# Reworked weight ternarisation prologue: split weight loads, work shared between GpSimd, ScalarE and VectorE, shared scratch storage, and early input transposes alternating between two PSUM banks

A Trainium2 kernel in raw Bass, reviewed for correctness before it was run.

## The reference

~~~python
import numpy as np
import jax
import jax.numpy as jnp
def _softmax(x, axis=-1):
    return jax.nn.softmax(x, axis=axis)
def _gelu(x):
    return jax.nn.gelu(x, approximate=True)
def _silu(x):
    return jax.nn.silu(x)
def _sigmoid(x):
    return jax.nn.sigmoid(x)
def _layernorm(x, axis=-1, eps=1e-5):
    m = jnp.mean(x, axis=axis, keepdims=True)
    v = jnp.var(x, axis=axis, keepdims=True)
    return (x - m) / jnp.sqrt(v + eps)
def _scatter_add(tgt, idx, src, axis=0):
    return tgt.at[idx].add(src)
def _segment_sum(src, seg, n):
    return jax.ops.segment_sum(src, seg, n)
kernel_name = 'mk_conv_preact_d1_conv_nhwc256_26b083'
def setup_inputs(seed: int = 0):
    np.random.seed(seed)
    _w = jnp.asarray
    def _rec_inputs():
        import jax
        import jax.numpy as jnp
        _gk = jax.random.key(seed)
        x = -0.0003957 + 1 * jax.random.normal(jax.random.fold_in(_gk, 1), (16, 56, 56, 256), jnp.float32)
        return x
    x = _rec_inputs()
    def _L0_conv_setup():
        import jax, jax.numpy as jnp
        import numpy as np
        def _threshold(w):
            return 0.7 * jnp.mean(jnp.abs(w))
        def _compute_alpha(w):
            t = _threshold(w)
            kept = jnp.where(w > t, w, 0.0) + jnp.where(w < -t, w, 0.0)
            kept_abs = jnp.abs(kept)
            n = jnp.sum((kept_abs > 0).astype(w.dtype))
            return jnp.sum(kept_abs) / n
        def _ternary(w):
            t = _threshold(w)
            return jnp.sign(jnp.sign(w + t) + jnp.sign(w - t))
        key = jax.random.key(seed)
        k1, k2 = jax.random.split(key)
        x = jax.random.normal(k1, (16, 56, 56, 256), dtype=jnp.float32)
        W = jax.random.normal(k2, (3, 3, 256, 256), dtype=jnp.float32) * 0.02
        b = jnp.zeros((256,), dtype=jnp.float32)
        return {'x': x, 'W': W, 'b': b}
    _L0_conv_all = _L0_conv_setup()
    _L0_conv_in = {k: v for k, v in _L0_conv_all.items() if k in ('W', 'b', )}
    del _L0_conv_all
    return {
        "x": x,
        "L0_conv_W": _L0_conv_in["W"],
        "L0_conv_b": _L0_conv_in["b"],
    }
def reference(x, L0_conv_W, L0_conv_b):
    import jax
    import jax.numpy as jnp
    def _L0_conv_ref(x, W, b):
        import jax, jax.numpy as jnp
        import numpy as np
        def _threshold(w):
            return 0.7 * jnp.mean(jnp.abs(w))
        def _compute_alpha(w):
            t = _threshold(w)
            kept = jnp.where(w > t, w, 0.0) + jnp.where(w < -t, w, 0.0)
            kept_abs = jnp.abs(kept)
            n = jnp.sum((kept_abs > 0).astype(w.dtype))
            return jnp.sum(kept_abs) / n
        def _ternary(w):
            t = _threshold(w)
            return jnp.sign(jnp.sign(w + t) + jnp.sign(w - t))
        alpha = _compute_alpha(W)
        w_q = alpha * _ternary(W)
        y = jax.lax.conv_general_dilated(x, w_q, window_strides=(1, 1), padding='SAME', dimension_numbers=('NHWC', 'HWIO', 'NHWC'))
        return jax.nn.relu(y + b)
    def _gn(v, G=32, eps=1e-5):
        B_, H_, W_, C_ = v.shape
        g = v.reshape(B_, H_, W_, G, C_ // G)
        m = jnp.mean(g, axis=(1, 2, 4), keepdims=True)
        s = jnp.var(g, axis=(1, 2, 4), keepdims=True)
        return ((g - m) / jnp.sqrt(s + eps)).reshape(v.shape)
    def _ln_c(v, eps=1e-6):
        m = jnp.mean(v, axis=-1, keepdims=True)
        s = jnp.var(v, axis=-1, keepdims=True)
        return (v - m) / jnp.sqrt(s + eps)
    def _ln_t(v, eps=1e-5):
        m = jnp.mean(v, axis=-1, keepdims=True)
        s = jnp.var(v, axis=-1, keepdims=True)
        return (v - m) / jnp.sqrt(s + eps)
    def _to_tokens(v):
        B_, H_, W_, C_ = v.shape
        return v.reshape(B_, H_ * W_, C_)
    def _from_tokens(t, like):
        return t.reshape(like.shape)
    x = x + _L0_conv_ref(_gn(x), L0_conv_W, L0_conv_b)
    return x
_drawn_inputs = setup_inputs
def setup_inputs(seed=0):
    import zlib
    import numpy as np
    out = dict(_drawn_inputs(seed))
    spreads = {'L0_conv_b': (0.0, 0.1)}
    factors = {}
    for name, (base, spread) in spreads.items():
        noise = np.random.default_rng([zlib.crc32(name.encode()), seed]).standard_normal(out[name].shape)
        drawn = base * np.exp(spread * noise) if base else spread * noise
        out[name] = jnp.asarray(drawn.astype(out[name].dtype))
    for name, factor in factors.items():
        out[name] = (out[name] * factor).astype(out[name].dtype)
    return out
~~~

## The kernel before

This version passed the check below.

~~~python
from contextlib import ExitStack
import concourse.bass as bass
from concourse import mybir
F32 = mybir.dt.float32
F16 = mybir.dt.float16
ALU = mybir.AluOpType
ACT = mybir.ActivationFunctionType
BATCH, ROWS, COLS, CH = 16, 56, 56, 256
KH, KW = 3, 3
P = 128
HALVES = CH // P
GROUP_CH = CH // 32
EPS = 1e-5
THRESHOLD = 0.7
SPLIT_SCALE = 128.0
QUARTERS = 4
UNITS = BATCH * QUARTERS
UROWS = ROWS // QUARTERS
PAIRS = UROWS // 2
NPOS = PAIRS * COLS
BLOCK = 2 * COLS
BLOCKS = UROWS // 2
BATCHES = ((0, 4), (4, 3))
PCOLS = COLS + 2
TROWS = 4 * PAIRS
BANK = 512
XSLOTS = 8
ZSLOTS = 4
LEAD = 5
FILTER = (1, 2, 0, 3)
FIRST_ROW = (0, 2 * PAIRS, 3 * PAIRS, 1)
ROW_STEP = (2, 1, 1, 2)
TIN_GAPS = (0, 1, 2, 3)
TOUT_GAPS = ((5, 7), (1, 3))
MEAN_GAP, VAR_GAP = 5, 7
CHAIN = 8
def build(nc, x, w, b, out):
    x_units = x.rearrange("n h w c -> (n h w) c").rearrange("(u t p) c -> u p t c", t=BLOCKS, p=BLOCK)
    out_units = out.rearrange("n h w c -> (n h w) c").rearrange("(u t p) c -> u p t c", t=BLOCKS, p=BLOCK)
    n_weights = KH * KW * CH * CH
    w_len = n_weights // P
    with ExitStack() as ctx:
        def sb(name, shape, dt=F32):
            return ctx.enter_context(nc.sbuf_tensor(name, shape, dt))
        def ps(name, shape):
            return ctx.enter_context(nc.psum_tensor(name, shape, F32))
        def sem(name):
            return ctx.enter_context(nc.semaphore(name))
        x_nat = sb("x_nat", [P, XSLOTS, BLOCKS, CH])
        xT = sb("xT", [P, 2, HALVES, ROWS + 2, COLS])
        U = sb("U", [P, HALVES, TROWS, COLS])
        Z = sb("Z", [P, ZSLOTS, 2, HALVES, TROWS, PCOLS], F16)
        Y = sb("Y", [P, 2, UROWS * COLS])
        AB = sb("AB", [P, 2, NPOS])
        m1_sb = sb("m1_sb", [P, NPOS])
        filt = sb("filt", [P, 4, KW, HALVES, CH], F16)
        ident = sb("ident", [P, P])
        ones = sb("ones", [P, P])
        group_avg = sb("group_avg", [P, P])
        bias = sb("bias", [P, HALVES])
        part_sums = sb("part_sums", [P, HALVES, QUARTERS * 2, 6])
        ch_stats = sb("ch_stats", [P, HALVES, 2])
        mean = sb("mean", [P, HALVES])
        neg2mean = sb("neg2mean", [P, HALVES])
        dev = sb("dev", [P, HALVES])
        spread = sb("spread", [P, HALVES])
        var = sb("var", [P, HALVES])
        std = sb("std", [P, HALVES])
        inv0 = sb("inv0", [P, HALVES])
        corr = sb("corr", [P, HALVES])
        scale = sb("scale", [P, HALVES])
        w_sum = sb("w_sum", [P, 1])
        thr = sb("thr", [P, 1])
        neg_thr = sb("neg_thr", [P, 1])
        kept = sb("kept", [P, 2])
        kept_all = sb("kept_all", [P, 2])
        inv_n = sb("inv_n", [P, 1])
        alpha = sb("alpha", [P, 1])
        w_raw = x_nat[:, 5:8].rearrange("p s t c -> p (s t c)")[:, 0:w_len]
        w_abs = xT[:, 1].rearrange("p h r c -> p (h r c)")[:, 0:w_len]
        w_neg = Z[:, 2].rearrange("p a h r c -> p (a h r c)")[:, 0:w_len]
        w_ter = Z[:, 3].rearrange("p a h r c -> p (a h r c)")[:, 0:w_len]
        tern = w_ter.rearrange("p (k n) -> p k n", k=KH)
        tap_sum = w_neg[:, 0:w_len // KH]
        M1 = ps("M1", [P, BANK])
        M2 = ps("M2", [P, BANK])
        M03 = ps("M03", [P, 2, 2, BANK])
        tin = ps("tin", [P, BANK])
        tout = ps("tout", [P, BANK])
        w_loaded = sem("w_loaded")
        b_loaded = sem("b_loaded")
        x_loaded = [sem(f"x_loaded{i}") for i in range(XSLOTS)]
        x_stored = sem("x_stored")
        consts_made = sem("consts_made")
        pads_made = sem("pads_made")
        w_abs_made = sem("w_abs_made")
        w_sums = sem("w_sums")
        w_step = sem("w_step")
        tin_done = sem("tin_done")
        xt_evac = sem("xt_evac")
        bn_done = sem("bn_done")
        ch_stats_ready = sem("ch_stats_ready")
        group_sums = sem("group_sums")
        spread_ready = sem("spread_ready")
        var_read = sem("var_read")
        std_made = sem("std_made")
        stat_step = sem("stat_step")
        u_made = sem("u_made")
        hi_made = sem("hi_made")
        lo_made = sem("lo_made")
        mm_done = sem("mm_done")
        m1_copied = sem("m1_copied")
        ab_made = sem("ab_made")
        y_made = sem("y_made")
        relu_made = sem("relu_made")
        tout_done = sem("tout_done")
        added = sem("added")
        block = ctx.enter_context(nc.Block())
        def present(s, inside):
            if inside:
                return True, True, True, True
            return s + LEAD < UNITS, 0 <= s + 1 < UNITS, 0 <= s < UNITS, s >= 1
        @block.sync
        def _(sp):
            sp.dma_start(w_raw.rearrange("p (k c) -> p k c", c=CH),
                         w.rearrange("a b (k p) c -> p (a b k) c", p=P)).then_inc(w_loaded, 16)
            for u in range(XSLOTS):
                if u == 5:
                    sp.wait_ge(w_step, 5)
                sp.dma_start(x_nat[0:BLOCK, u], x_units[u]).then_inc(x_loaded[u], 16)
            def store(s, slot):
                sp.wait_ge(added, 4 * s + 4)
                sp.dma_start(out_units[s], x_nat[0:BLOCK, slot]).then_inc(x_stored, 16)
                sp.wait_ge(x_stored, 16 * s + 16)
            with sp.Fori(0, UNITS // XSLOTS - 1) as k:
                for slot in range(XSLOTS):
                    store(k * XSLOTS + slot, slot)
                    sp.dma_start(x_nat[0:BLOCK, slot], x_units[k * XSLOTS + (slot + XSLOTS)]
                                 ).then_inc(x_loaded[slot], 16)
            for s in range(UNITS - XSLOTS, UNITS):
                store(s, s % XSLOTS)
        @block.gpsimd
        def _(pool):
            pool.dma_start(bias[:, :], b.rearrange("(h p) -> p h", p=P),
                           allow_slow_non_contiguous=True).then_inc(b_loaded, 16)
            pool.memset(ones[:, :], 1.0).then_inc(consts_made, 1)
            pool.memset(ident[:, :], 0.0).then_inc(consts_made, 1)
            pool.memset(group_avg[:, :], 1.0 / GROUP_CH).then_inc(consts_made, 1)
            pool.memset(Z[:, 0:2, :, :, :, 0:PCOLS:PCOLS - 1].rearrange("p s a h r c -> p (s a h r) c"),
                        0.0).then_inc(pads_made, 1)
            pool.wait_ge(consts_made, 3)
            pool.affine_select(out=ident[:, :], in_=ident[:, :], compare_op=ALU.not_equal, fill=1.0, base=0,
                               pattern=[[-1, P]], channel_multiplier=1).then_inc(consts_made, 1)
            g_view = group_avg[:, :].rearrange("p (g e) -> p g e", e=GROUP_CH)
            pool.affine_select(out=g_view, in_=g_view, compare_op=ALU.is_ge, fill=0.0, base=0,
                               pattern=[[-GROUP_CH, P // GROUP_CH], [0, GROUP_CH]],
                               channel_multiplier=1).then_inc(consts_made, 1)
            pool.wait_ge(consts_made, 5)
            pool.affine_select(out=g_view, in_=g_view, compare_op=ALU.is_ge, fill=0.0, base=GROUP_CH - 1,
                               pattern=[[GROUP_CH, P // GROUP_CH], [0, GROUP_CH]],
                               channel_multiplier=-1).then_inc(consts_made, 1)
            pool.wait_ge(w_step, 11)
            pool.memset(Z[:, 2:4, :, :, :, 0:PCOLS:PCOLS - 1].rearrange("p s a h r c -> p (s a h r) c"),
                        0.0).then_inc(pads_made, 1)
        @block.scalar
        def _(act):
            act.wait_ge(w_loaded, 16)
            act.activation(w_abs, w_raw, ACT.Abs, accum_out=w_sum[:, :]).then_inc(w_abs_made, 1)
            def evacuate(u, j, n):
                half, (first, count) = n // 2, BATCHES[n % 2]
                t, par = j % QUARTERS, j // QUARTERS % 2
                act.wait_ge(tin_done, 4 * u + n + 1)
                if t == 0 and n == 0 and not (type(u) is int and u < 2 * QUARTERS):
                    act.wait_ge(u_made, 2 * u - 2 * QUARTERS)
                if type(u) is int and u == QUARTERS and n == 0:
                    act.wait_ge(w_step, 8)
                row = 1 + UROWS * t + 2 * first
                act.activation(xT[:, par, half, row:row + 2 * count, :].rearrange("p r c -> p (r c)"),
                               tin[:, 0:count * BLOCK], ACT.Copy).then_inc(xt_evac, 1)
            def high(v, j, half):
                slot = j % ZSLOTS
                act.wait_ge(u_made, 2 * v + half + 1)
                if half == 0:
                    if type(v) is int and v < 2:
                        act.wait_ge(pads_made, 1)
                    else:
                        act.wait_ge(pads_made, 2)
                        act.wait_ge(mm_done, 8 * v - 15)
                act.activation(Z[:, slot, 0, half, :, 1:COLS + 1], U[:, half], ACT.Copy,
                               scale=scale[:, half:half + 1]).then_inc(hi_made, 1)
            def copy_m1(s, c):
                act.wait_ge(mm_done, 8 * s + 4 * c + 1)
                if not (type(s) is int and 2 * s + c < 1):
                    act.wait_ge(ab_made, 2 * s + c)
                act.activation(m1_sb[:, :], M1[:, 0:NPOS], ACT.Copy).then_inc(m1_copied, 1)
            def relu(s, c):
                act.wait_ge(y_made, 2 * s + c + 1)
                act.activation(Y[:, c], Y[:, c], ACT.Relu, bias=bias[:, c:c + 1],
                               scale=alpha[:, :]).then_inc(relu_made, 1)
            def step(s, j, inside=False):
                do_tin, do_tr, do_mm, do_end = present(s, inside)
                if do_end:
                    relu(s - 1, 1)
                if do_tr and (j + 1) % QUARTERS == 0:
                    m4 = s + 1
                    act.wait_ge(var_read, (j_image(m4) + 1) if type(s) is int else image_of(s, j + 1) + 1)
                    act.activation(std[:, :], var[:, :], ACT.Sqrt).then_inc(std_made, 1)
                if do_tin:
                    evacuate(s + LEAD, j + LEAD, 0)
                if do_mm:
                    copy_m1(s, 0)
                if do_tr:
                    high(s + 1, j + 1, 0)
                if do_tin:
                    for n in (1, 2, 3):
                        evacuate(s + LEAD, j + LEAD, n)
                if do_mm:
                    if s_is(s, 0):
                        act.wait_ge(b_loaded, 16)
                        act.wait_ge(w_step, 14)
                    relu(s, 0)
                    copy_m1(s, 1)
                if do_tr:
                    high(s + 1, j + 1, 1)
            def s_is(s, n):
                return type(s) is int and s == n
            def j_image(n):
                return n // QUARTERS
            def image_of(s, j):
                return images[0] * 2 + j // QUARTERS
            images = [None]
            for s in range(-LEAD, 1):
                step(s, s)
            with act.Fori(0, (UNITS - 8) // 8) as k:
                images[0] = k
                for j in range(1, 9):
                    step(k * 8 + j, j, True)
            for s in range(UNITS - 7, UNITS + 1):
                step(s, s)
        @block.vector
        def _(dve):
            dve.wait_ge(w_sums, 1)
            dve.tensor_scalar(thr[:, :], tout[:, 0:1], 1.0 / n_weights, THRESHOLD, ALU.mult, ALU.mult
                              ).then_inc(w_step, 1)
            dve.wait_ge(w_step, 1)
            dve.tensor_scalar(neg_thr[:, :], thr[:, :], -1.0, None, ALU.mult).then_inc(w_step, 1)
            dve.wait_ge(w_step, 2)
            dve.tensor_scalar(w_neg, w_raw, neg_thr[:, :], None, ALU.is_le).then_inc(w_step, 2)
            dve.wait_ge(w_step, 4)
            dve.scalar_tensor_tensor(w_ter, w_raw, thr[:, :], w_neg, ALU.is_ge, ALU.subtract
                                     ).then_inc(w_step, 1)
            dve.wait_ge(w_step, 5)
            flat = [filt[:, i].rearrange("p k h c -> p (k h c)") for i in range(4)]
            dve.tensor_tensor(tap_sum, tern[:, 0], tern[:, 2], ALU.add).then_inc(w_step, 1)
            dve.wait_ge(w_abs_made, 1)
            dve.scalar_tensor_tensor(w_abs, w_abs, thr[:, :], w_abs, ALU.is_gt, ALU.mult,
                                     accum_out=kept[:, 1:2]).then_inc(w_step, 1)
            dve.wait_ge(w_step, 7)
            dve.tensor_scalar(w_abs, w_abs, 0.0, None, ALU.is_gt, ALU.add, accum_out=kept[:, 0:1]
                              ).then_inc(w_step, 1)
            dve.tensor_scalar(tap_sum, tap_sum, 0.5, None, ALU.mult).then_inc(w_step, 1)
            dve.tensor_scalar(flat[0], tern[:, 0], -1.0, None, ALU.mult)
            dve.tensor_copy(flat[3], tern[:, 2])
            dve.wait_ge(w_step, 9)
            dve.scalar_tensor_tensor(flat[1], tern[:, 1], 0.5, tap_sum, ALU.mult, ALU.add).then_inc(w_step, 1)
            dve.scalar_tensor_tensor(flat[2], tern[:, 1], -0.5, tap_sum, ALU.mult, ALU.add).then_inc(w_step, 1)
            def make_alpha():
                dve.wait_ge(w_sums, 2)
                dve.tensor_copy(kept_all[:, :], tout[:, 2:4]).then_inc(w_step, 1)
                dve.wait_ge(w_step, 12)
                dve.reciprocal(inv_n[:, :], kept_all[:, 0:1]).then_inc(w_step, 1)
                dve.wait_ge(w_step, 13)
                dve.scalar_tensor_tensor(alpha[:, :], kept_all[:, 1:2], 1.0 / SPLIT_SCALE, inv_n[:, :],
                                         ALU.mult, ALU.mult).then_inc(w_step, 1)
            def partial_stats(u, j, n):
                half, (first, count) = n // 2, BATCHES[n % 2]
                t, par = j % QUARTERS, j // QUARTERS % 2
                dve.wait_ge(xt_evac, 4 * u + n + 1)
                row = 1 + UROWS * t + 2 * first
                dve.bn_stats(part_sums[:, half, 2 * t + n % 2],
                             xT[:, par, half, row:row + 2 * count, :].rearrange("p r c -> p (r c)")
                             ).then_inc(bn_done, 1)
            def channel_stats():
                for half in range(HALVES):
                    ins = dve.bn_aggr(ch_stats[:, half], part_sums[:, half].rearrange("p n k -> p (n k)"))
                ins.then_inc(ch_stats_ready, 1)
            def group_mean(m):
                at = m * CHAIN
                dve.wait_ge(group_sums, 2 * m + 1)
                dve.tensor_copy(mean[:, :], tin[:, 0:HALVES]).then_inc(stat_step, 1)
                dve.wait_ge(stat_step, at + 1)
                dve.tensor_tensor(dev[:, :], ch_stats[:, :, 0], mean[:, :], ALU.subtract).then_inc(stat_step, 1)
                dve.wait_ge(stat_step, at + 2)
                dve.tensor_tensor(spread[:, :], dev[:, :], dev[:, :], ALU.mult).then_inc(stat_step, 1)
                dve.tensor_scalar(neg2mean[:, :], mean[:, :], -2.0, None, ALU.mult)
                dve.wait_ge(stat_step, at + 3)
                dve.tensor_tensor(spread[:, :], spread[:, :], ch_stats[:, :, 1], ALU.add).then_inc(spread_ready, 1)
            def group_var(m):
                dve.wait_ge(group_sums, 2 * m + 2)
                dve.tensor_scalar(var[:, :], tin[:, 8:8 + HALVES], EPS, None, ALU.add).then_inc(var_read, 1)
            def group_scale(m, par):
                at = m * CHAIN
                for half in range(HALVES):
                    dve.tensor_scalar(xT[:, par, half, 0:ROWS + 2:ROWS + 1, :],
                                      ones[:, 0:2 * COLS].rearrange("p (r c) -> p r c", r=2),
                                      mean[:, half:half + 1], None, ALU.mult)
                dve.wait_ge(std_made, m + 1)
                dve.reciprocal(inv0[:, :], std[:, :]).then_inc(stat_step, 1)
                dve.wait_ge(stat_step, at + 4)
                dve.tensor_tensor(corr[:, :], inv0[:, :], inv0[:, :], ALU.mult).then_inc(stat_step, 1)
                dve.wait_ge(stat_step, at + 5)
                dve.tensor_tensor(corr[:, :], corr[:, :], var[:, :], ALU.mult).then_inc(stat_step, 1)
                dve.wait_ge(stat_step, at + 6)
                dve.tensor_scalar(corr[:, :], corr[:, :], -0.5 * SPLIT_SCALE, 1.5 * SPLIT_SCALE,
                                  ALU.mult, ALU.add).then_inc(stat_step, 1)
                dve.wait_ge(stat_step, at + 7)
                dve.tensor_tensor(scale[:, :], corr[:, :], inv0[:, :], ALU.mult).then_inc(stat_step, 1)
                dve.wait_ge(stat_step, at + 8)
            def transform(j, half):
                t, par = j % QUARTERS, j // QUARTERS % 2
                row = UROWS * t
                src, dst = xT[:, par, half], U[:, half]
                dve.tensor_tensor(dst[:, 0:UROWS].rearrange("p r c -> p (r c)"),
                                  src[:, row + 2:row + 2 + UROWS].rearrange("p r c -> p (r c)"),
                                  src[:, row:row + UROWS].rearrange("p r c -> p (r c)"), ALU.subtract)
                even, odd = src[:, row + 1:row + 1 + UROWS:2], src[:, row + 2:row + 2 + UROWS:2]
                dve.scalar_tensor_tensor(dst[:, UROWS:UROWS + PAIRS], even, neg2mean[:, half:half + 1], odd,
                                         ALU.add, ALU.add)
                dve.tensor_tensor(dst[:, UROWS + PAIRS:TROWS], odd, even, ALU.subtract).then_inc(u_made, 1)
            def low(v, j, half):
                slot = j % ZSLOTS
                dve.wait_ge(hi_made, 2 * v + half + 1)
                dve.scalar_tensor_tensor(Z[:, slot, 1, half, :, 1:COLS + 1], U[:, half],
                                         scale[:, half:half + 1], Z[:, slot, 0, half, :, 1:COLS + 1],
                                         ALU.mult, ALU.subtract).then_inc(lo_made, 1)
            def sum_and_difference(s, c):
                dve.wait_ge(m1_copied, 2 * s + c + 1)
                dve.wait_ge(mm_done, 8 * s + 4 * c + 2)
                dve.tensor_tensor(AB[:, 0], m1_sb[:, :], M2[:, 0:NPOS], ALU.add)
                dve.tensor_tensor(AB[:, 1], m1_sb[:, :], M2[:, 0:NPOS], ALU.subtract).then_inc(ab_made, 1)
            def join(s, c, first=False):
                dve.wait_ge(mm_done, 8 * s + 4 * c + 4)
                dve.wait_ge(ab_made, 2 * s + c + 1)
                if c == 1:
                    dve.wait_ge(tout_done, 4 * s + 1)
                elif not first:
                    dve.wait_ge(tout_done, 4 * s - 2)
                dve.tensor_tensor(Y[:, c].rearrange("p (r j c) -> p j r c", j=2, c=COLS),
                                  AB[:, :].rearrange("p j (r c) -> p j r c", c=COLS),
                                  M03[:, c, :, 0:NPOS].rearrange("p j (r c) -> p j r c", c=COLS),
                                  ALU.add).then_inc(y_made, 1)
            def add_residual(s, j, c, n):
                first, count = BATCHES[n]
                dve.wait_ge(tout_done, 4 * s + 2 * c + n + 1)
                dst = x_nat[0:BLOCK, j % XSLOTS, first:first + count, c * P:(c + 1) * P]
                dve.tensor_tensor(dst, dst, tout[0:BLOCK, 0:count * P].rearrange("p (t c) -> p t c", c=P),
                                  ALU.add).then_inc(added, 1)
            def step(s, j, image, inside=False):
                do_tin, do_tr, do_mm, do_end = present(s, inside)
                u, v = s + LEAD, s + 1
                last_quarter = do_tin and (j + LEAD) % QUARTERS == QUARTERS - 1
                if do_end:
                    join(s - 1, 1)
                    add_residual(s - 1, j - 1, 0, 1)
                if do_tr and (j + 1) % QUARTERS == 0:
                    m = image(j + 1)
                    group_var(m)
                    group_scale(m, (j + 1) // QUARTERS % 2)
                if do_tr:
                    transform(j + 1, 0)
                if do_tin:
                    partial_stats(u, j + LEAD, 0)
                if do_mm:
                    sum_and_difference(s, 0)
                if do_end:
                    add_residual(s - 1, j - 1, 1, 0)
                if do_tin:
                    partial_stats(u, j + LEAD, 1)
                if do_tr:
                    low(v, j + 1, 0)
                if do_tin:
                    partial_stats(u, j + LEAD, 2)
                if do_mm:
                    join(s, 0, first=type(s) is int and s == 0)
                if do_end:
                    add_residual(s - 1, j - 1, 1, 1)
                if do_tin:
                    partial_stats(u, j + LEAD, 3)
                if last_quarter:
                    dve.wait_ge(bn_done, 4 * u + 4)
                if do_tr:
                    transform(j + 1, 1)
                if last_quarter:
                    channel_stats()
                if do_mm:
                    sum_and_difference(s, 1)
                if last_quarter:
                    group_mean(image(j + 2))
                if do_mm:
                    add_residual(s, j, 0, 0)
                if do_tr:
                    low(v, j + 1, 1)
            for s in range(-LEAD, 1):
                if s == 0:
                    make_alpha()
                step(s, s, lambda n: n // QUARTERS)
            with dve.Fori(0, (UNITS - 8) // 8) as k:
                for j in range(1, 9):
                    step(k * 8 + j, j, lambda n: k * 2 + n // QUARTERS, True)
            for s in range(UNITS - 7, UNITS + 1):
                step(s, s, lambda n: n // QUARTERS)
        @block.tensor
        def _(pe):
            pe.wait_ge(consts_made, 1)
            pe.wait_ge(w_abs_made, 1)
            pe.matmul(tout[:, 0:1], ones[:, :], w_sum[:, :], start=True, stop=True).then_inc(w_sums, 1)
            pe.wait_ge(consts_made, 6)
            def transpose_x(u, j, n):
                half, (first, count) = n // 2, BATCHES[n % 2]
                if n == 0:
                    slot = j % XSLOTS
                    pe.wait_ge(x_loaded[slot], 16 * load_round[0] + 16)
                if not (type(u) is int and u == 0 and n == 0):
                    pe.wait_ge(xt_evac, 4 * u + n)
                if j % QUARTERS == 0 and n == 0 and not (type(u) is int and u == 0):
                    pe.wait_ge(var_read, stats_read[0])
                for i in range(count):
                    ins = pe.transpose(tin[:, i * BLOCK:(i + 1) * BLOCK],
                                       x_nat[0:BLOCK, j % XSLOTS, first + i, half * P:(half + 1) * P],
                                       ident[0:BLOCK, 0:BLOCK])
                ins.then_inc(tin_done, 1)
            load_round = [0]
            stats_read = [0]
            def transpose_y(s, c, n):
                first, count = BATCHES[n]
                if n == 0:
                    pe.wait_ge(relu_made, 2 * s + c + 1)
                if not (type(s) is int and 4 * s + 2 * c + n == 0):
                    pe.wait_ge(added, 4 * s + 2 * c + n)
                for i in range(count):
                    ins = pe.transpose(tout[0:BLOCK, i * P:(i + 1) * P],
                                       Y[:, c, (first + i) * BLOCK:(first + i + 1) * BLOCK], ident[:, :])
                ins.then_inc(tout_done, 1)
            def product(s, j, c, i):
                past = 2 * s + c
                if i == 1:
                    target = M1[:, 0:NPOS]
                    free, count = m1_copied, past
                elif i == 2:
                    target = M2[:, 0:NPOS]
                    free, count = ab_made, past
                else:
                    target = M03[:, c, i // 3, 0:NPOS]
                    free, count = y_made, past - 1
                if i != 3 and not (type(count) is int and count < 1):
                    pe.wait_ge(free, count)
                n = 0
                for kw in range(KW):
                    for half in range(HALVES):
                        for part in range(2):
                            first, row_step = FIRST_ROW[i], ROW_STEP[i]
                            ins = pe.matmul(target, filt[:, i, kw, half, c * P:(c + 1) * P],
                                            Z[:, j % ZSLOTS, part, half,
                                              first:first + row_step * (PAIRS - 1) + 1:row_step, kw:kw + COLS],
                                            start=n == 0, stop=n == 2 * KW * HALVES - 1)
                            n += 1
                ins.then_inc(mm_done, 1)
            def step(s, j, image, inside=False):
                do_tin, do_tr, do_mm, do_end = present(s, inside)
                load_round[0] = image(j + LEAD, 2 * QUARTERS)
                stats_read[0] = image(j + LEAD, QUARTERS)
                last_quarter = do_tin and (j + LEAD) % QUARTERS == QUARTERS - 1
                if do_mm:
                    pe.wait_ge(hi_made, 2 * s + 2)
                    pe.wait_ge(lo_made, 2 * s + 2)
                for g in range(8):
                    if do_mm:
                        product(s, j, g // 4, FILTER[g % 4])
                    if do_tin and g in TIN_GAPS:
                        transpose_x(s + LEAD, j + LEAD, TIN_GAPS.index(g))
                    if do_end and g in TOUT_GAPS[1]:
                        transpose_y(s - 1, 1, TOUT_GAPS[1].index(g))
                    if do_mm and g in TOUT_GAPS[0]:
                        transpose_y(s, 0, TOUT_GAPS[0].index(g))
                    if last_quarter and g == MEAN_GAP:
                        m = image(j + 2, QUARTERS)
                        pe.wait_ge(ch_stats_ready, m + 1)
                        pe.wait_ge(xt_evac, 16 * m + 16)
                        pe.matmul(tin[:, 0:HALVES], group_avg[:, :], ch_stats[:, :, 0],
                                  start=True, stop=True).then_inc(group_sums, 1)
                    if last_quarter and g == VAR_GAP:
                        m = image(j + 2, QUARTERS)
                        pe.wait_ge(spread_ready, m + 1)
                        pe.matmul(tin[:, 8:8 + HALVES], group_avg[:, :], spread[:, :],
                                  start=True, stop=True).then_inc(group_sums, 1)
                if type(s) is int and s == -1:
                    pe.wait_ge(w_step, 11)
                    pe.matmul(tout[:, 2:4], ones[:, :], kept[:, :], start=True, stop=True).then_inc(w_sums, 1)
            for s in range(-LEAD, 1):
                step(s, s, lambda n, size: n // size)
            with pe.Fori(0, (UNITS - 8) // 8) as k:
                for j in range(1, 9):
                    step(k * 8 + j, j, lambda n, size: k * (8 // size) + n // size, True)
            for s in range(UNITS - 7, UNITS + 1):
                step(s, s, lambda n, size: n // size)
def kernel(x, L0_conv_W, L0_conv_b):
    import numpy as _np
    import concourse.bacc as _bacc
    from concourse.bass_utils import run_bass_kernel_spmd as _run
    nc = _bacc.Bacc("TRN2", target_bir_lowering=False, num_devices=1)
    arrays, args = {}, []
    for name, a in (("x", x), ("w", L0_conv_W), ("b", L0_conv_b)):
        a = _np.ascontiguousarray(a)
        arrays[name] = a
        args.append(nc.dram_tensor(name, a.shape, mybir.dt.from_np(a.dtype), kind="ExternalInput").ap())
    args.append(nc.dram_tensor("out", arrays["x"].shape, F32, kind="ExternalOutput").ap())
    build(nc, *args)
    return _run(nc, [arrays], core_ids=[0]).results[0]["out"]
~~~

## The change

The change shortens the start of the kernel. Weights arrive in three row-sized loads, so the absolute sums begin sooner. The `is_le` and `is_gt` comparisons and the masking move to GpSimd, the two kept-weight sums move to ScalarE, and alpha is formed only just before the first ReLU needs it. The filters are built at twice their former value with plain adds, and alpha carries the compensating half. The first four units alternate their input transposes between `tin` and the still idle `tout`, so the PE need not wait for each evacuation.

~~~diff
--- before.py
+++ after.py
@@ -38,8 +38,9 @@
     x_units = x.rearrange("n h w c -> (n h w) c").rearrange("(u t p) c -> u p t c", t=BLOCKS, p=BLOCK)
     out_units = out.rearrange("n h w c -> (n h w) c").rearrange("(u t p) c -> u p t c", t=BLOCKS, p=BLOCK)
     n_weights = KH * KW * CH * CH
     w_len = n_weights // P
+    w_row = w_len // KH
     with ExitStack() as ctx:
         def sb(name, shape, dt=F32):
             return ctx.enter_context(nc.sbuf_tensor(name, shape, dt))
         def ps(name, shape):
@@ -49,11 +50,12 @@
         x_nat = sb("x_nat", [P, XSLOTS, BLOCKS, CH])
         xT = sb("xT", [P, 2, HALVES, ROWS + 2, COLS])
         U = sb("U", [P, HALVES, TROWS, COLS])
         Z = sb("Z", [P, ZSLOTS, 2, HALVES, TROWS, PCOLS], F16)
-        Y = sb("Y", [P, 2, UROWS * COLS])
-        AB = sb("AB", [P, 2, NPOS])
-        m1_sb = sb("m1_sb", [P, NPOS])
+        results = sb("results", [P, 7 * NPOS])
+        Y = results[:, 0:4 * NPOS].rearrange("p (c n) -> p c n", c=2)
+        AB = results[:, 4 * NPOS:6 * NPOS].rearrange("p (j n) -> p j n", j=2)
+        m1_sb = results[:, 6 * NPOS:7 * NPOS]
         filt = sb("filt", [P, 4, KW, HALVES, CH], F16)
         ident = sb("ident", [P, P])
         ones = sb("ones", [P, P])
         group_avg = sb("group_avg", [P, P])
@@ -68,35 +70,40 @@
         std = sb("std", [P, HALVES])
         inv0 = sb("inv0", [P, HALVES])
         corr = sb("corr", [P, HALVES])
         scale = sb("scale", [P, HALVES])
-        w_sum = sb("w_sum", [P, 1])
+        w_ter = sb("w_ter", [P, KH, w_row], F16)
+        w_sum = sb("w_sum", [P, KH])
         thr = sb("thr", [P, 1])
         neg_thr = sb("neg_thr", [P, 1])
         kept = sb("kept", [P, 2])
         kept_all = sb("kept_all", [P, 2])
         inv_n = sb("inv_n", [P, 1])
         alpha = sb("alpha", [P, 1])
-        w_raw = x_nat[:, 5:8].rearrange("p s t c -> p (s t c)")[:, 0:w_len]
-        w_abs = xT[:, 1].rearrange("p h r c -> p (h r c)")[:, 0:w_len]
-        w_neg = Z[:, 2].rearrange("p a h r c -> p (a h r c)")[:, 0:w_len]
-        w_ter = Z[:, 3].rearrange("p a h r c -> p (a h r c)")[:, 0:w_len]
-        tern = w_ter.rearrange("p (k n) -> p k n", k=KH)
-        tap_sum = w_neg[:, 0:w_len // KH]
+        w_raw = x_nat[:, 5:8].rearrange("p s t c -> p (s t c)")[:, 0:w_len].rearrange("p (k n) -> p k n", k=KH)
+        w_abs = Z[:, 2:4].rearrange("p s a h r c -> p (s a h r c)")[:, 0:2 * w_len].bitcast(F32).rearrange(
+            "p (k n) -> p k n", k=KH)
+        w_mark = results[:, 0:w_len // 2].bitcast(F16).rearrange("p (k n) -> p k n", k=KH)
         M1 = ps("M1", [P, BANK])
         M2 = ps("M2", [P, BANK])
         M03 = ps("M03", [P, 2, 2, BANK])
         tin = ps("tin", [P, BANK])
         tout = ps("tout", [P, BANK])
-        w_loaded = sem("w_loaded")
+        w_loaded = [sem(f"w_loaded{k}") for k in range(KH)]
         b_loaded = sem("b_loaded")
         x_loaded = [sem(f"x_loaded{i}") for i in range(XSLOTS)]
         x_stored = sem("x_stored")
         consts_made = sem("consts_made")
         pads_made = sem("pads_made")
         w_abs_made = sem("w_abs_made")
         w_sums = sem("w_sums")
-        w_step = sem("w_step")
+        thr_made = sem("thr_made")
+        below_made = sem("below_made")
+        ter_made = sem("ter_made")
+        filt_step = sem("filt_step")
+        kept_step = sem("kept_step")
+        kept_summed = sem("kept_summed")
+        alpha_step = sem("alpha_step")
         tin_done = sem("tin_done")
         xt_evac = sem("xt_evac")
         bn_done = sem("bn_done")
         ch_stats_ready = sem("ch_stats_ready")
@@ -114,20 +121,25 @@
         y_made = sem("y_made")
         relu_made = sem("relu_made")
         tout_done = sem("tout_done")
         added = sem("added")
+        def transposed(u, n):
+            return tout if type(u) is int and u < QUARTERS and n % 2 else tin
         block = ctx.enter_context(nc.Block())
         def present(s, inside):
             if inside:
                 return True, True, True, True
             return s + LEAD < UNITS, 0 <= s + 1 < UNITS, 0 <= s < UNITS, s >= 1
         @block.sync
         def _(sp):
-            sp.dma_start(w_raw.rearrange("p (k c) -> p k c", c=CH),
-                         w.rearrange("a b (k p) c -> p (a b k) c", p=P)).then_inc(w_loaded, 16)
+            for k in range(KH):
+                sp.dma_start(w_raw[:, k].rearrange("p (n c) -> p n c", c=CH),
+                             w[k].rearrange("b (k p) c -> p (b k) c", p=P)).then_inc(w_loaded[k], 16)
             for u in range(XSLOTS):
                 if u == 5:
-                    sp.wait_ge(w_step, 5)
+                    sp.wait_ge(ter_made, KH)
+                    sp.wait_ge(below_made, KH)
+                    sp.wait_ge(w_abs_made, KH)
                 sp.dma_start(x_nat[0:BLOCK, u], x_units[u]).then_inc(x_loaded[u], 16)
             def store(s, slot):
                 sp.wait_ge(added, 4 * s + 4)
                 sp.dma_start(out_units[s], x_nat[0:BLOCK, slot]).then_inc(x_stored, 16)
@@ -158,26 +170,35 @@
             pool.wait_ge(consts_made, 5)
             pool.affine_select(out=g_view, in_=g_view, compare_op=ALU.is_ge, fill=0.0, base=GROUP_CH - 1,
                                pattern=[[GROUP_CH, P // GROUP_CH], [0, GROUP_CH]],
                                channel_multiplier=-1).then_inc(consts_made, 1)
-            pool.wait_ge(w_step, 11)
+            pool.wait_ge(thr_made, 2)
+            for k in range(KH):
+                pool.tensor_scalar(w_mark[:, k], w_raw[:, k], neg_thr[:, :], None, ALU.is_le
+                                   ).then_inc(below_made, 1)
+            pool.wait_ge(ter_made, KH)
+            pool.wait_ge(w_abs_made, KH)
+            pool.tensor_scalar(w_mark, w_abs, thr[:, :], None, ALU.is_gt).then_inc(kept_step, 1)
+            pool.wait_ge(kept_step, 1)
+            pool.tensor_tensor(w_abs, w_abs, w_mark, ALU.mult).then_inc(kept_step, 1)
+            pool.wait_ge(kept_summed, 2)
             pool.memset(Z[:, 2:4, :, :, :, 0:PCOLS:PCOLS - 1].rearrange("p s a h r c -> p (s a h r) c"),
                         0.0).then_inc(pads_made, 1)
         @block.scalar
         def _(act):
-            act.wait_ge(w_loaded, 16)
-            act.activation(w_abs, w_raw, ACT.Abs, accum_out=w_sum[:, :]).then_inc(w_abs_made, 1)
+            for k in range(KH):
+                act.wait_ge(w_loaded[k], 16)
+                act.activation(w_abs[:, k], w_raw[:, k], ACT.Abs, accum_out=w_sum[:, k:k + 1]
+                               ).then_inc(w_abs_made, 1)
             def evacuate(u, j, n):
                 half, (first, count) = n // 2, BATCHES[n % 2]
                 t, par = j % QUARTERS, j // QUARTERS % 2
                 act.wait_ge(tin_done, 4 * u + n + 1)
                 if t == 0 and n == 0 and not (type(u) is int and u < 2 * QUARTERS):
                     act.wait_ge(u_made, 2 * u - 2 * QUARTERS)
-                if type(u) is int and u == QUARTERS and n == 0:
-                    act.wait_ge(w_step, 8)
                 row = 1 + UROWS * t + 2 * first
                 act.activation(xT[:, par, half, row:row + 2 * count, :].rearrange("p r c -> p (r c)"),
-                               tin[:, 0:count * BLOCK], ACT.Copy).then_inc(xt_evac, 1)
+                               transposed(u, n)[:, 0:count * BLOCK], ACT.Copy).then_inc(xt_evac, 1)
             def high(v, j, half):
                 slot = j % ZSLOTS
                 act.wait_ge(u_made, 2 * v + half + 1)
                 if half == 0:
@@ -214,17 +235,21 @@
                 if do_tin:
                     for n in (1, 2, 3):
                         evacuate(s + LEAD, j + LEAD, n)
                 if do_mm:
-                    if s_is(s, 0):
+                    if type(s) is int and s == 0:
                         act.wait_ge(b_loaded, 16)
-                        act.wait_ge(w_step, 14)
+                        act.wait_ge(alpha_step, 3)
                     relu(s, 0)
                     copy_m1(s, 1)
                 if do_tr:
                     high(s + 1, j + 1, 1)
-            def s_is(s, n):
-                return type(s) is int and s == n
+                if type(s) is int and s == -1:
+                    act.wait_ge(kept_step, 1)
+                    act.wait_ge(filt_step, 5)
+                    act.activation(w_ter[:, :], w_mark, ACT.Copy, accum_out=kept[:, 0:1]).then_inc(kept_summed, 1)
+                    act.wait_ge(kept_step, 2)
+                    act.activation(w_abs, w_abs, ACT.Copy, accum_out=kept[:, 1:2]).then_inc(kept_summed, 1)
             def j_image(n):
                 return n // QUARTERS
             def image_of(s, j):
                 return images[0] * 2 + j // QUARTERS
@@ -240,39 +265,32 @@
         @block.vector
         def _(dve):
             dve.wait_ge(w_sums, 1)
             dve.tensor_scalar(thr[:, :], tout[:, 0:1], 1.0 / n_weights, THRESHOLD, ALU.mult, ALU.mult
-                              ).then_inc(w_step, 1)
-            dve.wait_ge(w_step, 1)
-            dve.tensor_scalar(neg_thr[:, :], thr[:, :], -1.0, None, ALU.mult).then_inc(w_step, 1)
-            dve.wait_ge(w_step, 2)
-            dve.tensor_scalar(w_neg, w_raw, neg_thr[:, :], None, ALU.is_le).then_inc(w_step, 2)
-            dve.wait_ge(w_step, 4)
-            dve.scalar_tensor_tensor(w_ter, w_raw, thr[:, :], w_neg, ALU.is_ge, ALU.subtract
-                                     ).then_inc(w_step, 1)
-            dve.wait_ge(w_step, 5)
+                              ).then_inc(thr_made, 1)
+            dve.wait_ge(thr_made, 1)
+            dve.tensor_scalar(neg_thr[:, :], thr[:, :], -1.0, None, ALU.mult).then_inc(thr_made, 1)
+            for k in range(KH):
+                dve.wait_ge(below_made, k + 1)
+                dve.scalar_tensor_tensor(w_ter[:, k], w_raw[:, k], thr[:, :], w_mark[:, k],
+                                         ALU.is_ge, ALU.subtract).then_inc(ter_made, 1)
+            dve.wait_ge(ter_made, KH)
             flat = [filt[:, i].rearrange("p k h c -> p (k h c)") for i in range(4)]
-            dve.tensor_tensor(tap_sum, tern[:, 0], tern[:, 2], ALU.add).then_inc(w_step, 1)
-            dve.wait_ge(w_abs_made, 1)
-            dve.scalar_tensor_tensor(w_abs, w_abs, thr[:, :], w_abs, ALU.is_gt, ALU.mult,
-                                     accum_out=kept[:, 1:2]).then_inc(w_step, 1)
-            dve.wait_ge(w_step, 7)
-            dve.tensor_scalar(w_abs, w_abs, 0.0, None, ALU.is_gt, ALU.add, accum_out=kept[:, 0:1]
-                              ).then_inc(w_step, 1)
-            dve.tensor_scalar(tap_sum, tap_sum, 0.5, None, ALU.mult).then_inc(w_step, 1)
-            dve.tensor_scalar(flat[0], tern[:, 0], -1.0, None, ALU.mult)
-            dve.tensor_copy(flat[3], tern[:, 2])
-            dve.wait_ge(w_step, 9)
-            dve.scalar_tensor_tensor(flat[1], tern[:, 1], 0.5, tap_sum, ALU.mult, ALU.add).then_inc(w_step, 1)
-            dve.scalar_tensor_tensor(flat[2], tern[:, 1], -0.5, tap_sum, ALU.mult, ALU.add).then_inc(w_step, 1)
+            dve.tensor_tensor(flat[3], w_ter[:, 0], w_ter[:, 2], ALU.add).then_inc(filt_step, 1)
+            dve.wait_ge(filt_step, 1)
+            dve.tensor_tensor(flat[1], flat[3], w_ter[:, 1], ALU.add).then_inc(filt_step, 1)
+            dve.tensor_tensor(flat[2], flat[3], w_ter[:, 1], ALU.subtract).then_inc(filt_step, 1)
+            dve.tensor_scalar(flat[0], w_ter[:, 0], -2.0, None, ALU.mult).then_inc(filt_step, 1)
+            dve.wait_ge(filt_step, 3)
+            dve.tensor_scalar(flat[3], w_ter[:, 2], 2.0, None, ALU.mult).then_inc(filt_step, 1)
             def make_alpha():
                 dve.wait_ge(w_sums, 2)
-                dve.tensor_copy(kept_all[:, :], tout[:, 2:4]).then_inc(w_step, 1)
-                dve.wait_ge(w_step, 12)
-                dve.reciprocal(inv_n[:, :], kept_all[:, 0:1]).then_inc(w_step, 1)
-                dve.wait_ge(w_step, 13)
-                dve.scalar_tensor_tensor(alpha[:, :], kept_all[:, 1:2], 1.0 / SPLIT_SCALE, inv_n[:, :],
-                                         ALU.mult, ALU.mult).then_inc(w_step, 1)
+                dve.tensor_copy(kept_all[:, :], tout[:, 2:4]).then_inc(alpha_step, 1)
+                dve.wait_ge(alpha_step, 1)
+                dve.reciprocal(inv_n[:, :], kept_all[:, 0:1]).then_inc(alpha_step, 1)
+                dve.wait_ge(alpha_step, 2)
+                dve.scalar_tensor_tensor(alpha[:, :], kept_all[:, 1:2], 0.5 / SPLIT_SCALE, inv_n[:, :],
+                                         ALU.mult, ALU.mult).then_inc(alpha_step, 1)
             def partial_stats(u, j, n):
                 half, (first, count) = n // 2, BATCHES[n % 2]
                 t, par = j % QUARTERS, j // QUARTERS % 2
                 dve.wait_ge(xt_evac, 4 * u + n + 1)
@@ -379,8 +397,10 @@
                 if do_tr:
                     low(v, j + 1, 0)
                 if do_tin:
                     partial_stats(u, j + LEAD, 2)
+                if type(s) is int and s == 0:
+                    make_alpha()
                 if do_mm:
                     join(s, 0, first=type(s) is int and s == 0)
                 if do_end:
                     add_residual(s - 1, j - 1, 1, 1)
@@ -400,10 +420,8 @@
                     add_residual(s, j, 0, 0)
                 if do_tr:
                     low(v, j + 1, 1)
             for s in range(-LEAD, 1):
-                if s == 0:
-                    make_alpha()
                 step(s, s, lambda n: n // QUARTERS)
             with dve.Fori(0, (UNITS - 8) // 8) as k:
                 for j in range(1, 9):
                     step(k * 8 + j, j, lambda n: k * 2 + n // QUARTERS, True)
@@ -411,22 +429,29 @@
                 step(s, s, lambda n: n // QUARTERS)
         @block.tensor
         def _(pe):
             pe.wait_ge(consts_made, 1)
-            pe.wait_ge(w_abs_made, 1)
-            pe.matmul(tout[:, 0:1], ones[:, :], w_sum[:, :], start=True, stop=True).then_inc(w_sums, 1)
+            for k in range(KH):
+                pe.wait_ge(w_abs_made, k + 1)
+                ins = pe.matmul(tout[:, 0:1], ones[:, :], w_sum[:, k:k + 1], start=k == 0, stop=k == KH - 1)
+            ins.then_inc(w_sums, 1)
             pe.wait_ge(consts_made, 6)
             def transpose_x(u, j, n):
                 half, (first, count) = n // 2, BATCHES[n % 2]
                 if n == 0:
                     slot = j % XSLOTS
                     pe.wait_ge(x_loaded[slot], 16 * load_round[0] + 16)
-                if not (type(u) is int and u == 0 and n == 0):
+                if type(u) is int and u < QUARTERS:
+                    if 4 * u + n == 1:
+                        pe.wait_ge(thr_made, 1)
+                    if 4 * u + n > 1:
+                        pe.wait_ge(xt_evac, 4 * u + n - 1)
+                else:
                     pe.wait_ge(xt_evac, 4 * u + n)
                 if j % QUARTERS == 0 and n == 0 and not (type(u) is int and u == 0):
                     pe.wait_ge(var_read, stats_read[0])
                 for i in range(count):
-                    ins = pe.transpose(tin[:, i * BLOCK:(i + 1) * BLOCK],
+                    ins = pe.transpose(transposed(u, n)[:, i * BLOCK:(i + 1) * BLOCK],
                                        x_nat[0:BLOCK, j % XSLOTS, first + i, half * P:(half + 1) * P],
                                        ident[0:BLOCK, 0:BLOCK])
                 ins.then_inc(tin_done, 1)
             load_round = [0]
@@ -472,11 +497,16 @@
                 last_quarter = do_tin and (j + LEAD) % QUARTERS == QUARTERS - 1
                 if do_mm:
                     pe.wait_ge(hi_made, 2 * s + 2)
                     pe.wait_ge(lo_made, 2 * s + 2)
+                if type(s) is int and s == 0:
+                    pe.wait_ge(filt_step, 5)
                 for g in range(8):
                     if do_mm:
                         product(s, j, g // 4, FILTER[g % 4])
+                    if type(s) is int and s == 0 and g == 0:
+                        pe.wait_ge(kept_summed, 2)
+                        pe.matmul(tout[:, 2:4], ones[:, :], kept[:, :], start=True, stop=True).then_inc(w_sums, 1)
                     if do_tin and g in TIN_GAPS:
                         transpose_x(s + LEAD, j + LEAD, TIN_GAPS.index(g))
                     if do_end and g in TOUT_GAPS[1]:
                         transpose_y(s - 1, 1, TOUT_GAPS[1].index(g))
@@ -492,11 +522,8 @@
                         m = image(j + 2, QUARTERS)
                         pe.wait_ge(spread_ready, m + 1)
                         pe.matmul(tin[:, 8:8 + HALVES], group_avg[:, :], spread[:, :],
                                   start=True, stop=True).then_inc(group_sums, 1)
-                if type(s) is int and s == -1:
-                    pe.wait_ge(w_step, 11)
-                    pe.matmul(tout[:, 2:4], ones[:, :], kept[:, :], start=True, stop=True).then_inc(w_sums, 1)
             for s in range(-LEAD, 1):
                 step(s, s, lambda n, size: n // size)
             with pe.Fori(0, (UNITS - 8) // 8) as k:
                 for j in range(1, 9):
~~~

## The check

The check is the build for the chip, then a run in the instruction-level simulator with its race detector on. The run must end, and the outputs must be finite and agree with the reference within bounds. The ways it can end:

A. it passes
B. a data race: two accesses to the same memory (SBUF, PSUM or DRAM) that nothing orders, a PSUM bank conflict among them
C. a semaphore race: a wait that different increments can meet, or an increment or clear that is not ordered with a wait and can change what the wait sees
D. deadlock or hang: instructions wait on each other for ever, whether the build finds the cycle, the simulator stops, or the run times out
E. NaN or inf turns up in an output or on the way
F. wrong values: finite, but they differ from the reference by more than the check allows
G. a read of memory that was never written or still holds another tile's data, or an access out of bounds
H. the build refuses the kernel: no space, an operand or instruction that the hardware rules do not allow, or a check of the builder such as low-precision accumulation
I. the chip stops the program with an error

## The review, before the run

**Aliased scratch.**
- `w_mark` covers fp32 words 0..2303 of `results`, so it lies over `Y` (0..1567) and most of `AB` (1568..2351). `m1_sb` starts at 2352 and is clear of it.
- The first overwrite is `AB[:, 0]` in `sum_and_difference(0, 0)`, which waits for `m1_copied` 1. ScalarE issues that copy after the s == -1 block, which has read `w_mark` and waited for `kept_step` 2, GpSimd's last read of it. Ordered; `Y` follows later.
- `w_abs` takes 9216 of the 12992 fp16 elements of Z slots 2 and 3, and the byte offset 25984 is 4-byte aligned. GpSimd's pad memset waits for `kept_summed` 2, and `high(2)` waits for `pads_made` 2. The pads plus columns 1..56 rewrite every element before the PE reads it.
- `w_abs` has left `xT[:, 1]`, so dropping the wait at u == 4 is right.
- `w_raw` in x slots 5..7 is read by ScalarE, GpSimd and VectorE. The load of u == 5 waits for `ter_made`, `below_made` and `w_abs_made`, each at 3.

**GpSimd chain.** The GpSimd page of the Trainium skill warns that consecutive Pool instructions do not order its cores. Here `pool.wait_ge(kept_step, 1)` separates the mask from the multiply. The second write of `w_mark` waits for `ter_made` 3, behind VectorE's reads. No GpSimd operand is in PSUM.

**`w_ter` and filters.**
- ScalarE uses `w_ter` as a dump only after `filt_step` 5, when all five filter instructions are done.
- `flat[3]` first holds w0+w2. It is rewritten after `filt_step` 3, when `flat[1]` and `flat[2]` have read it.
- The PE waits for `filt_step` 5 before its first product.
- The filters are -2w0, w0+w2+w1, w0+w2-w1 and 2w2. All are exact in fp16 and twice the old ones, and alpha uses `0.5 / SPLIT_SCALE`. The (kw, half, c) order is unchanged.

**PSUM.**
- With i = 4u+n, even i goes to `tin` and odd i to `tout`. Transpose i needs evacuation i-2, which is count i-1, and the code waits for `4 * u + n - 1`. For i == 1 it waits for `thr_made` 1, so VectorE has read the sum in `tout`.
- At i == 16 the wait returns to 16. The group mean matmul also waits for 16.
- The kept matmul at s == 0 therefore follows the last evacuation of `tout`. The next write, `transpose_y(0, 0, 0)`, waits for `relu_made` 1, which follows `alpha_step` 3 and so VectorE's read of `tout[:, 2:4]`. This meets the Trainium skill's PSUM bank-collision rule.
- The three threshold matmuls use start on k == 0 and stop on k == 2, each behind its own `w_abs_made` count.

**Cycles.**
- GpSimd finishes the constants before it waits for `thr_made` 2, so the PE's `consts_made` 6 is met.
- ScalarE's s == -1 tail needs only GpSimd and the early VectorE filters. GpSimd needs only `ter_made` and `w_abs_made` before both `kept_step` increments.
- At s == 0 the PE issues the kept matmul after product 0. VectorE reaches `make_alpha` after evacuation (5, 2). ScalarE waits for `alpha_step` 3 only after all four evacuations.
- The loop counts of `tin_done`, `xt_evac` and `mm_done` are untouched. Each new compute semaphore has one incrementing engine, and each weight load has its own.

**Space and reads.** The tensors add up to about 208,400 bytes per partition, against about 208 KiB usable in the Trainium skill's SBUF page. Both `kept` columns and all three `w_sum` columns are written before use.

**Numerics.** The sums change order only. A flipped ternary weight would need a weight within about 1e-9 of the threshold, which is unlikely.

**Least trust.** The size-changing `.bitcast(F32)` and `.bitcast(F16)` views, GpSimd compares with a pointer scalar and fp16 output, and `ACT.Copy` with `accum_out` over a three-dimensional operand are all new to this kernel. Strides and offsets divide evenly and the accumulators are fp32, so no rule in sight refuses them.

A 86%, B 4%, C 1%, D 2%, E 1%, F 2%, G 1%, H 3%, I 0%.

Forecast: A.

## The result

The version passed the check.

## An earlier try

An earlier version of this change failed with a data race:

~~~text
RaceCondition: Single-core race (core 0)
WRITE(results) without proper synchronization with prior op READ(results) which is Pool instruction #18, but this WRITE is only synchronized with Pool instructions through #17.
Prior Instruction I-311 :  PL TensorTensor wait:S[kept_step]>=1 out=[dt.float32@Z_set+6496:[[12992, 128], [1, 4608]]] in=[dt.float32@Z_set+6496:[[12992, 128], [1, 4608]], dt.float16@results_set:[[5488, 128], [1, 4608]]] op=AluOpType.mult  update:S[kept_step]++1
Current Instruction I-370 : ACT Activation wait:S[kept_step]>=1 out=[dt.float16@results_set:[[5488, 128], [1, 4608]], dt.float32@kept_set:[[2, 128], [1, 1]]] in=[dt.float16@results_set:[[5488, 128], [1, 4608]], 0, 1, 0] func=ActivationFunctionType.Copy  update:S[kept_summed]++1
~~~

From that version to this one:

~~~diff
--- before.py
+++ after.py
@@ -245,7 +245,8 @@
                     high(s + 1, j + 1, 1)
                 if type(s) is int and s == -1:
                     act.wait_ge(kept_step, 1)
-                    act.activation(w_mark, w_mark, ACT.Copy, accum_out=kept[:, 0:1]).then_inc(kept_summed, 1)
+                    act.wait_ge(filt_step, 5)
+                    act.activation(w_ter[:, :], w_mark, ACT.Copy, accum_out=kept[:, 0:1]).then_inc(kept_summed, 1)
                     act.wait_ge(kept_step, 2)
                     act.activation(w_abs, w_abs, ACT.Copy, accum_out=kept[:, 1:2]).then_inc(kept_summed, 1)
             def j_image(n):
~~~

## Why

The evidence is one pass and one earlier failure. The two versions differ in a single place, the ScalarE sum of the mask.

**The mask sum, where the earlier try raced.** GpSimd reads `w_mark` for the last time in `pool.tensor_tensor(w_abs, w_abs, w_mark, ALU.mult)`, which takes `kept_step` to 2. The earlier ScalarE line was `act.activation(w_mark, w_mark, ACT.Copy, accum_out=kept[:, 0:1])`, behind `kept_step` 1 only. The sum needed only the accumulator, but the instruction also wrote its elementwise output over `w_mark`.

The message names this pair: a Pool `TensorTensor` reading `results_set`, and an ACT `Activation` writing it, both under `wait:S[kept_step]>=1`. Nothing ordered the two.

The passing line writes into `w_ter[:, :]`, so both engines only read `w_mark` in that window. The new output has an order of its own: `act.wait_ge(filt_step, 5)`. All five VectorE filter instructions, the last readers of `w_ter`, raise that count. `kept_step` 1 alone would not order those filter reads. By the code, `high(0, 0, 1)` just before this block also waits for `u_made` 2, which VectorE raises from instructions it issues after the filters, so the new wait states outright an order that the program appears to have already; the version without it was not run. Keeping the old output but waiting for `kept_step` 2 should also order the reported pair, with less overlap (not run).

**`w_mark` over `Y` and `AB`.** It takes 2304 words of `results`; `Y` ends at 1568 and `AB` at 2352. The first later writer is `sum_and_difference(0, 0)`, which waits for `m1_copied` 1. ScalarE issues that copy after the s == -1 block, where it has read the mask and waited for `kept_step` 2. There is a second path: `sum_and_difference(0, 0)` also waits for `mm_done` 2, and the PE waits for `kept_summed` 2 before the product that raises it.

**`w_abs` over Z slots 2 and 3.** GpSimd's pad memset waits for `kept_summed` 2, so both ScalarE sums are done. ScalarE's `high` for unit 2, the first in the loop, waits for `pads_made` 2. Waiting for `kept_summed` 1 would let the memset touch `w_abs` under the second sum (not run).

**`tout` as a second transpose bank.** With i = 4u + n, odd i goes to `tout` for u below 4. Transpose i reuses the bank of i - 2, whose evacuation is count i - 1, and the code has `pe.wait_ge(xt_evac, 4 * u + n - 1)`. For i = 1 the earlier user is the threshold sum, so the wait is `thr_made` 1. From i = 16 the wait is again `4 * u + n`. For i from 2 to 15, one count less would let the PE write a bank still being evacuated (not run).

The kept matmul follows the image-0 mean matmul, which already waited for `xt_evac` 16. The next transpose into `tout` waits for `relu_made` 1. That ReLU waits for `alpha_step` 3, behind VectorE's read of `tout[:, 2:4]`.

**Progress.** `make_alpha` needs `w_sums` 2, which the PE raises after its first product at s == 0. That product needs no alpha, and ScalarE raises the `kept_summed` 2 that the kept matmul waits for before its own s == 0 step, so no circle forms through alpha.

**Numbers.** Every filter is twice its old value, and `0.5 / SPLIT_SCALE` halves alpha. The filter values are small integers and exact in fp16.

**What is not settled.** The pass does not single out which of these waits are needed; only the mask sum was tried another way. The message also does not show whether the earlier race would have changed any value: the copy writes back what it read.

## On a chip

Nothing shown ran on a chip, so the shorter start that the change aims at and the real overlap of GpSimd, ScalarE and VectorE are unmeasured. The ordering argument rests on the code's semaphores and the simulator's race detector; nothing shown measures how close any weight lies to the threshold under a chip's summation order.

## The review in hindsight

The forecast was right. The deciding step followed each scratch buffer to its last reader and next writer. It has the fact that separates this version from the failed try: "ScalarE uses `w_ter` as a dump only after `filt_step` 5, when all five filter instructions are done". It also notes that the s == -1 block "has read `w_mark` and waited for `kept_step` 2, GpSimd's last read of it", which holds in both versions and orders the later write of `AB`.

One gap is real. The review did not state that the ScalarE mask sum and GpSimd's multiply may run at the same time, and that for `w_mark` this is safe because neither writes it. Setting `act.wait_ge(kept_step, 1)` beside the multiply that raises the count to 2 shows it.

Its place of least trust was the size-changing `.bitcast` views and operand legality. The failure shown was in the ordering of shared scratch, so that was the tighter spot. The margin of "about 1e-9" for a flipped weight was given without working.

## What to carry to other kernels

When an instruction is used only for its accumulator, treat its elementwise output as a real write, and order it against every other reader and writer of that buffer. Before a scratch result shared by two engines is overwritten, check that the counts waited for include each engine's last reader, not just the producer: here `kept_step` 1 marked the mask as made and 2 marked it as read by GpSimd. If the output is moved to another buffer, look up that buffer's last readers as well and check that the write is ordered after them.
